# A change to a kernel

A Trainium2 kernel in raw Bass. Each change is traced through the code before it is run; then its result is given, and at the end why.

## The inputs

The reference program's inputs, by name, type and shape:

~~~text
L0_attn_X: float32 [1, 4096, 256]
L0_attn_Wq: float32 [256, 256]
L0_attn_bq: float32 [256]
L0_attn_Wk: float32 [256, 256]
L0_attn_bk: float32 [256]
L0_attn_Wv: float32 [256, 256]
L0_attn_bv: float32 [256]
L0_ffn_wqkv: float32 [2, 256, 1536]
L0_ffn_q_scale: float32 [2, 64]
L0_ffn_k_scale: float32 [2, 64]
L0_ffn_wo: float32 [2, 512, 256]
L0_ffn_ln_g: float32 [2, 256]
L0_ffn_ln_b: float32 [2, 256]
L0_ffn_w1: float32 [2, 256, 1364]
L0_ffn_b1: float32 [2, 1364]
L0_ffn_w2: float32 [2, 682, 256]
L0_ffn_b2: float32 [2, 256]
L0_c: float32 [1, 256]
L0_wmod: float32 [256, 1536]
L1_attn_W_Q: float32 [256, 256]
L1_attn_W_K: float32 [256, 256]
L1_attn_W_V: float32 [256, 256]
L1_attn_W_O: float32 [256, 256]
L1_ffn_gate_w: float32 [256, 8]
L1_ffn_w1: float32 [8, 256, 1024]
L1_ffn_w2: float32 [8, 1024, 256]
L1_c: float32 [1, 256]
L1_wmod: float32 [256, 1536]
~~~

## The kernel

This version passes the check below. Parts that the changes do not touch are left out, as marked.

~~~python
import math
from contextlib import ExitStack, contextmanager
import numpy as np
import concourse.bass as bass
from concourse import mybir
F32 = mybir.dt.float32
F16 = mybir.dt.float16
BF16 = mybir.dt.bfloat16
I32 = mybir.dt.int32
U32 = mybir.dt.uint32
ACT = mybir.ActivationFunctionType
ALU = mybir.AluOpType
AX = mybir.AxisListType
P = 128
N = 4096
# ... lines 16 to 18 left out
CHUNK = 512
# ... lines 20 to 23 left out
DEPTH, HEADS, DH, WINDOW = 2, 8, 64, 128
INNER = HEADS * DH
# ... lines 26 to 78 left out
def statistics_on_vector(dve, m, b, s):
    even, odd, sq_even, sq_odd = m.six[:, :, 1], m.six[:, :, 4], m.six[:, :, 2], m.six[:, :, 5]
    dve.tensor_tensor(b.half_gap[:, :], even, odd, ALU.subtract).then_inc(s["moments"], 1)
# ... lines 82 to 154 left out
def statistics_of_part(dve, m, b, s, n):
# ... lines 156 to 158 left out
    dve.tensor_tensor(b.half_gap[:, part], even, odd, ALU.subtract).then_inc(s["moments"], 1)
# ... lines 160 to 215 left out
def attention0_projections(nc, m, a):
    with ExitStack() as ctx:
# ... lines 218 to 221 left out
        bcol = {n: sb(f"b{n}", [P, KD]) for n in "qk"}
# ... lines 223 to 226 left out
        with stage(nc, "a0", "w_in", "normed", "turned", "ht", "mm", "high", "ev", "v", "v_high", "v_low") as (block, s):
            @block.sync
            def _(sp):
                for n in "qkv":
                    sp.dma_start(w[n][:, :, :], a[f"W{n}"].rearrange("(k p) e -> p k e", p=P)).then_inc(s["w_in"], 16)
                for n in "qk":
# ... lines 233 to 236 left out
            def _(dve):
                credit(dve, s["normed"], s["ev"], s["v"])
                def norm(c, u):
                    need(dve, s["turned"], KD * (c - 1))
                    for j in range(TPC):
                        t = c * TPC + j
                        n = dve.tensor_scalar(normed[:, u, j:j + 1, :], m.x[:, bass.ts(t, 1), :], m.mean[:, bass.ts(t, 1)],
                                              m.rstd[:, bass.ts(t, 1)], ALU.subtract, ALU.mult)
                    n.then_inc(s["normed"], 1)
                def outputs(c, u):
                    dve.wait_ge(s["w_in"], 16 * LOADS)
                    for n in range(2 * KD):
                        need(dve, s["high"], 2 * KD * c + n + 1)
                        to, b = (m.qt, bcol["q"]) if n < KD else (m.kt, bcol["k"])
                        dve.scalar_tensor_tensor(to[:, n % KD, 1, bass.ts(c, CHUNK)], m.ps[:, 2 + n, :], b[:, n % KD:n % KD + 1],
                                                 to[:, n % KD, 0, bass.ts(c, CHUNK)], ALU.add, ALU.subtract).then_inc(s["ev"], 1)
# ... lines 253 to 261 left out
                def high(c, u):
                    act.wait_ge(s["w_in"], 16 * LOADS)
                    for n in range(2 * KD):
                        need(act, s["mm"], 6 * c + n + 1)
                        to, b = (m.qt, bcol["q"]) if n < KD else (m.kt, bcol["k"])
                        act.activation(to[:, n % KD, 0, bass.ts(c, CHUNK)], m.ps[:, 2 + n, :], ACT.Identity,
                                       bias=b[:, n % KD:n % KD + 1]).then_inc(s["high"], 1)
                    for b in range(2):
                        need(act, s["v"], 2 * c + b + 1)
                        act.copy(m.v[:, bass.ts(c * 2 + b, 2), 0:D], v[:, b, :, :]).then_inc(s["v_high"], 1)
# ... lines 272 to 279 left out
            def _(pool):
                credit(pool, s["v_low"])
                pool.memset(m.v[:, :, D:D + V_ONES], 1.0)
                def low(c, u):
                    for b in range(2):
                        need(pool, s["v_high"], 2 * c + b + 1)
                        pool.tensor_tensor(m.v[:, bass.ts(c * 2 + b, 2), D + V_ONES:], v[:, b, :, :], m.v[:, bass.ts(c * 2 + b, 2), 0:D],
                                           ALU.subtract).then_inc(s["v_low"], 1)
                in_pairs(pool, CHUNKS, low)
            @block.tensor
            def _(pe):
# ... lines 291 to 298 left out
                def products(c, u):
                    pe.wait_ge(s["w_in"], 16 * LOADS)
                    need(pe, s["ht"], KD * (c + 1))
                    for n in range(2 * KD):
                        need(pe, s["ev"], 2 * KD * (c - 1) + n + 1)
                        o = n % KD
                        for k in range(KD):
                            mm = pe.matmul(m.ps[:, 2 + n, :], w["qk"[n // KD]][:, k, o * P:(o + 1) * P], ht[:, u, k, :],
# ... lines 307 to 323 left out
        self.layer, self.to, self.at, self.width, self.loads = layer, to, at, width, loads
# ... lines 325 to 343 left out
        to = whole[:, 0:2 * D].rearrange("p (k e) -> p k e", k=2)
# ... lines 345 to 356 left out
        to = whole[:, 0:PIECE].rearrange("p (k e) -> p k e", k=tiles)
# ... lines 358 to 360 left out
def attention0(nc, m, f):
    Q = 2 * P
# ... lines 363 to 365 left out
    RING, PARTS, SCORE_BANKS = 24, 4, 3
    OUT, TOP = 3, 7
    WIDE = D + V_ONES
    def after(eng, sem, n):
        if n > 0:
            eng.wait_ge(sem, n)
    with ExitStack() as ctx:
# ... lines 373 to 375 left out
        parts = sb("parts", [P, PARTS, 2, 2, Q], F16)
# ... lines 377 to 387 left out
        with stage(nc, "s0", "w_whole", "w_scaled", "w_high", "w_low", "w_free", "w_out", "ones", "scored", "copied", "max", "merged", "turned", "top", "lowered", "diagonal", "spread", "shift", "less", "exp", "high", "low", "pv",
                   "recip", "gated", "x") as (block, s):
            @block.gpsimd
            def _(pool):
                pool.memset(ones[:, :], 1.0).then_inc(s["ones"], 1)
                def split_piece(n):
# ... lines 394 to 400 left out
                    pool.tensor_tensor(split[:, 1, 0:width], whole[:, 0:width], split[:, 0, 0:width], ALU.subtract).then_inc(s["w_low"], 1)
# ... lines 402 to 423 left out
            def _(pe):
# ... lines 425 to 445 left out
                def weigh(n):
# ... lines 447 to 450 left out
                    for u in range(2):
                        out = m.ps[:, OUT + 2 * (b % 2) + u, :]
                        for t in range(2):
                            high, low = (parts[:, n % PARTS, part, t, u * P:(u + 1) * P] for part in range(2))
# ... lines 455 to 470 left out
            def _(act):
# ... lines 472 to 475 left out
                def take_shift(b):
                    act.wait_ge(s["spread"], b + 1)
                    after(act, s["less"], KEY_PAIRS * (b - 1))
                    act.copy(shift[:, b % 2, :], m.ps[:, TOP, Q:2 * Q]).then_inc(s["shift"], 1)
                def soften(n):
# ... lines 481 to 485 left out
                    act.copy(parts[:, n % PARTS, 0, :, :], now).then_inc(s["high"], 1)
                for n in range(STEPS + SOFT):
                    if n < STEPS:
                        copy(n)
                    if n % KEY_PAIRS == 2 and KEY_PAIRS < n <= STEPS + 2:
                        take_shift(n // KEY_PAIRS - 1)
# ... lines 492 to 494 left out
            def _(dve):
                def less(n):
# ... lines 497 to 499 left out
                    dve.tensor_tensor(now, now, shift[:, b % 2, :].unsqueeze(1).broadcast_to([P, 2, Q]), ALU.subtract).then_inc(s["less"], 1)
                def low(n):
                    dve.wait_ge(s["high"], n + 1)
                    dve.tensor_tensor(parts[:, n % PARTS, 1, :, :], ring[:, n % RING, :, :], parts[:, n % PARTS, 0, :, :],
                                      ALU.subtract).then_inc(s["low"], 1)
# ... lines 505 to 567 left out
def transformer_input(nc, m, f, next_c, next_wmod):
    NEG = -1e30
    FIRST, SLOTS = TPC, 3
    GATES_AFTER = 6
    with ExitStack() as ctx:
# ... lines 573 to 578 left out
        with stage(nc, "y0", "table_in", "attention_in", "zeroed", "selected", "spread", "minus", "normed", "scaled", "y", "rows_out", *MODULATION, *STATISTICS) as (block, s):
            parts = slice(0, FIRST), slice(FIRST, TILES)
# ... lines 581 to 608 left out
            def _(dve):
                statistics_on_vector(dve, m, b, s)
                replicate_on_vector(dve, b, s)
                for n, part in enumerate(parts):
# ... lines 613 to 623 left out
            def _(pool):
# ... lines 625 to 629 left out
                for part in parts:
# ... lines 631 to 647 left out
ROW_STATISTICS = "moments", "half", "shifted", "sums", "var", "rstd", "back"
EARLY_TILES = 24
ROW_PARTS = (0, EARLY_TILES), (EARLY_TILES, TILES)
def half_rows_on_vector(dve, m, s, n):
# ... lines 652 to 654 left out
    dve.tensor_tensor(gap, even, odd, ALU.subtract).then_inc(s["moments"], 1)
# ... lines 656 to 669 left out
def rows_on_vector(dve, m, s, n):
# ... lines 671 to 675 left out
    dve.tensor_tensor(mean, first, second, ALU.add).then_inc(s["sums"], 1)
    dve.tensor_tensor(gap, first, second, ALU.subtract).then_inc(s["sums"], 1)
    dve.tensor_tensor(rstd, m.sq[:, 0, part], m.moved[:, 1, part], ALU.add).then_inc(s["sums"], 1)
    dve.wait_ge(s["sums"], 3)
    dve.tensor_scalar(mean, mean, 0.5, None, ALU.mult).then_inc(s["sums"], 1)
    dve.tensor_scalar(rstd, rstd, 1.0 / D, LN_EPS, ALU.mult, ALU.add).then_inc(s["sums"], 1)
    dve.scalar_tensor_tensor(gap, gap, 0.25, gap, ALU.mult, ALU.mult).then_inc(s["sums"], 1)
    dve.wait_ge(s["sums"], 6)
# ... lines 684 to 701 left out
    for to, name in ((b.lng, "ln_g"), (b.lnb, "ln_b")):
# ... lines 703 to 708 left out
def local_attention(nc, m, b, f, layer):
    SCALE = 64.0
    TERMS = (0, 0), (0, 1), (1, 0)
    QK = 2 * INNER
    PAIRS = HEADS // 2
    ROUNDS = 2
    RING, SLOTS, EDGE = 6, 3, 16
    Q_BANK, K_BANK, V_BANK, FOUND, SCORE, OUT = 0, 1, 2, 3, 5, 7
# ... lines 717 to 722 left out
    with ExitStack() as ctx:
# ... lines 724 to 731 left out
        squares = sb("squares", [P, QK])
        straight = sb("straight", [P, 2, QK])
# ... lines 734 to 736 left out
        parts = sb("parts", [P, 2, 2, 2, INNER], F16)
# ... lines 738 to 748 left out
        def exists(w):
            return 0 <= w < TILES
# ... lines 751 to 753 left out
        def after(eng, sem, n):
            if n > 0:
                eng.wait_ge(sem, n)
# ... lines 757 to 760 left out
        with stage(nc, f"la{layer}", "mlp_in", "six", *ROW_STATISTICS, "consts", "y_high", "y_low", "y_even", "y_odd", "edge", "qk_mm", "v_mm", "table_even", "table_odd", "cs", "squares", "summed", "ss", "rnorm",
                   "rot", "added", "qk", "high", "low", "q_even", "q_odd", "k_even", "k_odd", "q_next", "k_before", "found", "top", "shift", "shift_t", "rows_even", "rows_odd",
# ... lines 763 to 765 left out
                if w >= 0:
                    eng.wait_ge(sems[w % 2], 16 * (w // 2 + 1))
            def rows_landed(eng, w):
                eng.wait_ge(rows_in[w % 2], 16 * (2 * (w // 2 + 1) - (w % 2 == 0)))
            @block.sync
            def _(sp):
                sp.wait_ge(s["consts"], 1)
                def turn_shift(w):
                    sp.wait_ge(s["shift"], w + 1)
                    sp.dma_start_transpose(shift_t[:, w % 2, :], shift[:, w % 2, :]).then_inc(s["shift_t"], 16)
                def turn_k(w):
                    sp.wait_ge(s["low"], w + 1)
                    after(sp, s["score"], ROUNDS * (w - SLOTS + 1))
                    after(sp, s["k_before"], w - SLOTS + 1)
                    sp.dma_start_transpose(kt[:, w % SLOTS, :, :, 1, :].rearrange("p a g t -> p (a g) t"),
                                           parts[:, w % 2, 1, :, :].rearrange("p a e -> p (a e)")).then_inc(k_in[w % 2], 16)
                def turn_q(w):
                    sp.dma_start_transpose(qt[:, w % SLOTS, :, :, 0, :].rearrange("p a g t -> p (a g) t"),
                                           parts[:, w % 2, 0, :, :].rearrange("p a e -> p (a e)")).then_inc(q_in[w % 2], 16)
                def place_shift(w):
                    sp.wait_ge(s["shift_t"], 16 * (w + 1))
                    after(sp, s["score"], ROUNDS * (w - 1))
                    for b in range(2):
                        if exists(w - b):
                            sp.dma_start(m.band[0:1, (w - b) % 2, :, b, :], shift_t[0:HEADS, w % 2, :]).then_inc(rows_in[w % 2], 16)
                def turn_y(w):
                    sp.wait_ge(s["y_low"], w + 1)
                    after(sp, s["v_mm"], w - RING + 2)
                    if w % RING == RING - 1:
                        after(sp, s["edge"], w // RING)
                    at = EDGE + w % RING * P
                    sp.dma_start_transpose(yt[:, :, :, at:at + P].rearrange("p a k t -> p (a k) t"),
                                           y_parts[:, w % 2, :, :].rearrange("p a d -> p (a d)")).then_inc(y_in[w % 2], 16)
                def load_table(w):
# ... lines 800 to 807 stand in the diff
                        turn_k(i + 2)
                        turn_q(i + 2)
                    if exists(i + 1):
                        place_shift(i + 1)
                    if exists(i + 6):
                        turn_y(i + 6)
                    if i == LOAD:
                        load_mlp(sp, m, b, f, layer, s["mlp_in"])
                    if i == DOWN:
                        move_down(sp, m, s, 0)
                    if i == UP:
                        move_up(sp, m, s, 0)
                run(step)
                sp.wait_ge(s["mlp_in"], 16 * MLP_LOADS)
                sp.wait_ge(s["back"], 32)
            @block.gpsimd
            def _(pool):
                pool.memset(yt[:, :, 1, EDGE - 1:EDGE], 0.0)
                pool.memset(shift[:, :, :], 0.0)
                pool.memset(ones[:, :], 1.0)
                pool.memset(m.moved[:, :, :], 0.0)
                pool.memset(m.next[:, :, :], 0.0)
                pool.memset(b.b1[:, :, MLP_TILES - 1:MLP_TILES], 0.0)
                pool.tensor_scalar(gain_rot[:, :, 0, :], gain[:, :, 1, :], -1.0, None, ALU.mult)
                pool.tensor_copy(gain_rot[:, :, 1, :], gain[:, :, 0, :]).then_inc(s["consts"], 1)
                pool.wait_ge(s["consts"], 1)
                def normalise(w):
                    pool.wait_ge(s["rnorm"], w + 1)
                    pool.wait_ge(s["added"], w + 1)
                    whole = straight[:, w % 2, :].rearrange("p (h d) -> p h d", d=DH)
                    pool.tensor_tensor(whole, whole, rnorm[:, :].unsqueeze(2).broadcast_to([P, 2 * HEADS, DH]), ALU.mult).then_inc(s["qk"], 1)
                def low_o(w):
                    pool.wait_ge(s["ot_high"], w + 1)
                    pool.tensor_tensor(ot[:, 1, :, :].rearrange("p g t -> p (g t)"), o[:, :, :].rearrange("p r t -> p (r t)"),
                                       ot[:, 0, :, :].rearrange("p g t -> p (g t)"), ALU.subtract).then_inc(s["ot_low"], 1)
                def tables(w):
                    landed(pool, table_in, w)
                    after(pool, s["rot"], w - 1)
                    for n, g in ((0, gain), (1, gain_rot)):
                        t = pool.tensor_tensor(cs[:, w % 2, n, :].rearrange("p (q h d) -> p q h d", q=2, h=2),
                                               table[:, w % 2, 2 * n:2 * n + 2, :]
                                               .unsqueeze(2).broadcast_to([P, 2, 2, HALF]), g[:, :, :, :], ALU.mult)
                    t.then_inc(s["cs"], 1)
                def edge(w):
                    landed(pool, y_in, w - 1)
                    pool.wait_ge(s["v_mm"], w - RING + 1)
                    last = EDGE + RING * P - 1
                    pool.tensor_copy(yt[:, :, 1, EDGE - 1:EDGE], yt[:, :, 1, last:last + 1]).then_inc(s["edge"], 1)
                def low_y(w):
                    pool.wait_ge(s["y_high"], w + 1)
                    pool.tensor_tensor(y_parts[:, w % 2, 1, :], m.y[:, w, :], y_parts[:, w % 2, 0, :], ALU.subtract).then_inc(s["y_low"], 1)
                def add(w):
                    pool.wait_ge(s["rot"], w + 1)
# ... lines 861 to 880 stand in the diff
            @block.tensor
            def _(pe):
                pe.wait_ge(s["consts"], 1)
                def find(w, r):
                    if r == 0:
                        landed(pe, q_in, w)
                        landed(pe, k_in, w)
                        after(pe, s["k_before"], w)
                    after(pe, s["top"], ROUNDS * w + r)
                    first = 0 if w else 1
                    for g in range(2):
                        for h in range(2):
                            mm = pe.matmul(m.ps[:, FOUND + h, g * 2 * P + first * P:(g + 1) * 2 * P],
                                           qt[rows(h), w % SLOTS, 0, 2 * r + g, 0, :],
                                           kt[rows(h), w % SLOTS, 0, 2 * r + g, first:2, :].rearrange("p b k -> p (b k)"),
                                           start=True, stop=True, skip_group_check=True)
                    mm.then_inc(s["found"], 1)
                def score(w, r):
                    rows_landed(pe, w)
                    blocks = 1
                    if exists(w + 1):
                        blocks = 2
                        rows_landed(pe, w + 1)
                        pe.wait_ge(s["q_next"], w + 1)
                    after(pe, s["exp"], ROUNDS * w + r)
                    for b in range(blocks):
                        for h in range(2):
                            out = m.ps[:, SCORE + h, :].rearrange("p (g b q) -> p g b q", g=2, b=2)[:, :, b, :]
                            first = head(r, h, 0)
                            pe.matmul(out, m.spread[:, b, :], m.band[:, w % 2, first:first + 2, b, :], start=(b == 0), stop=False, skip_group_check=True)
                    for g in range(2):
                        for i, (own, key) in enumerate(TERMS):
                            for h in range(2):
                                mm = pe.matmul(m.ps[:, SCORE + h, g * 2 * P:(g * 2 + blocks) * P], kt[rows(h), w % SLOTS, key, 2 * r + g, 1, :],
# ... lines 915 to 980 left out
            def _(act):
# ... lines 982 to 989 left out
                        act.activation(weights[:, w % 2, r, :, :, 0, :],
                                       m.ps[:, SCORE:SCORE + 2, :].rearrange("p h (g b q) -> p h g b q", g=2, b=2)[:, :, :, 0, :],
                                       ACT.Exp, scale=SOFTEN).then_inc(s["exp"], 1)
                def queries_for_before(w):
                    landed(act, q_in, w)
                    after(act, s["score"], ROUNDS * (w - SLOTS))
                    act.activation(qt[:, (w - 1) % SLOTS, :, :, 1, :], qt[:, w % SLOTS, :, :, 0, :], ACT.Copy, scale=m.rebase[:, w:w + 1]).then_inc(s["q_next"], 1)
                def keys_before(w):
                    landed(act, k_in, w - 1)
                    after(act, s["found"], ROUNDS * (w - SLOTS + 1))
                    act.activation(kt[:, w % SLOTS, :, :, 0, :], kt[:, (w - 1) % SLOTS, :, :, 1, :], ACT.Copy, scale=m.rebase[:, w:w + 1]).then_inc(s["k_before"], 1)
                def high_o(w):
                    act.wait_ge(s["o"], ROUNDS * (w + 1))
                    after(act, s["proj"], w)
                    act.copy(ot[:, 0, :, :].rearrange("p g t -> p (g t)"), o[:, :, :].rearrange("p r t -> p (r t)")).then_inc(s["ot_high"], 1)
                def high(w):
                    act.wait_ge(s["qk"], w + 1)
                    landed(act, q_in, w - 2)
                    landed(act, k_in, w - 2)
                    act.copy(parts[:, w % 2, :, 0, :], straight[:, w % 2, :].rearrange("p (n e) -> p n e", n=2)).then_inc(s["high"], 1)
                def square(w):
                    act.wait_ge(s["qk_mm"], 2 * w + 2)
                    after(act, s["summed"], w)
                    act.activation(squares[:, :], m.ps[:, Q_BANK:K_BANK + 1, :].rearrange("p b e -> p (b e)"), ACT.Square).then_inc(s["squares"], 1)
                def take_v(w):
                    act.wait_ge(s["v_mm"], w + 1)
                    after(act, s["pv"], ROUNDS * (w - SLOTS + 2))
                    act.activation(v[:, w % SLOTS, :], m.ps[:, V_BANK, :], ACT.Copy, scale=1 / SCALE).then_inc(s["v"], 1)
                def take_shift(w):
                    act.wait_ge(s["top"], ROUNDS * (w + 1))
                    after(act, s["shift_t"], 16 * (w - 1))
                    act.activation(shift[:, w % 2, 0:HEADS], top[:, w % 2, :], ACT.Copy, scale=-1.0).then_inc(s["shift"], 1)
                def high_y(w):
# ... lines 1023 to 1048 stand in the diff
                dve.wait_ge(s["consts"], 1)
                def find(w, r):
                    dve.wait_ge(s["found"], ROUNDS * w + r + 1)
                    after(dve, s["top"], ROUNDS * w + r)
                    after(dve, s["shift"], w - 1)
                    first = 0 if w else P
                    for g in range(2):
                        for h in range(2):
                            n = head(r, h, g)
                            t = dve.tensor_tensor_reduce(masked[:, h, g, first:2 * P], m.ps[:, FOUND + h, g * 2 * P + first:(g + 1) * 2 * P], near[:, first:2 * P],
                                                         1.0, -3e38, ALU.add, ALU.max, top[:, w % 2, n:n + 1])
# ... lines 1060 to 1067 stand in the diff
                    after(dve, s["added"], w)
                    after(dve, s["low"], w - 1)
                    qk = m.ps[:, Q_BANK:K_BANK + 1, :].rearrange("p b (h d) -> p b h d", d=DH)
                    to = straight[:, w % 2, :].rearrange("p (b h d) -> p b h d", b=2, d=DH)
                    to_crossed = crossed[:, :].rearrange("p (b h d) -> p b h d", b=2, d=DH)
                    cos, sin = (cs[:, w % 2, n, :].rearrange("p (b d) -> p b d", b=2).unsqueeze(2) for n in range(2))
                    dve.tensor_tensor(to, qk, cos.broadcast_to([P, 2, HEADS, DH]), ALU.mult)
                    for half in range(2):
                        here, there = slice(half * HALF, (half + 1) * HALF), slice((1 - half) * HALF, (2 - half) * HALF)
                        t = dve.tensor_tensor(to_crossed[:, :, :, here], qk[:, :, :, there],
# ... lines 1078 to 1083 stand in the diff
                    dve.tensor_scalar(ss[:, :], ss[:, :], 1e-24 * SCALE ** 2, None, ALU.max).then_inc(s["ss"], 1)
                def divide(w, r):
                    dve.wait_ge(s["pv"], ROUNDS * w + r + 1)
                    after(dve, s["ot_low"], w)
                    dve.reciprocal(rtotal[:, :], m.ps[:, OUT, 2 * P:3 * P]).then_inc(s["recip"], 1)
                    dve.wait_ge(s["recip"], ROUNDS * w + r + 1)
                    dve.tensor_tensor(o[:, r, :].rearrange("p (d q) -> p d q", d=2), m.ps[:, OUT, 0:2 * P].rearrange("p (d q) -> p d q", d=2),
                                      rtotal[:, :].unsqueeze(1).broadcast_to([P, 2, P]), ALU.mult).then_inc(s["o"], 1)
                def residual(w):
                    dve.wait_ge(s["proj"], w + 1)
                    y = m.y[:, w, :]
                    dve.scalar_tensor_tensor(y, m.ps[:, V_BANK, 0:D], 1 / SCALE, y, ALU.mult, ALU.add).then_inc(s["y"], 1)
                def halves(w):
                    dve.wait_ge(s["y"], w + 1)
                    for h in range(2):
                        n = dve.bn_stats(m.y_six[:, h, w, :], m.y[:, w, h * P:(h + 1) * P])
                    n.then_inc(s["six"], 1)
                def step(i):
                    if exists(i + 2):
# ... lines 1103 to 1112 stand in the diff
                        divide(i - 1, 1)
                    if exists(i + 2):
                        find(i + 2, 0)
                    if exists(i + 4):
                        rotate(i + 4)
                    if exists(i + 2):
                        find(i + 2, 1)
                    if i == HALF_ROWS:
                        dve.wait_ge(s["six"], EARLY_TILES)
                        half_rows_on_vector(dve, m, s, 0)
                    if i == ROWS:
                        rows_on_vector(dve, m, s, 0)
                run(step)
                dve.wait_ge(s["mlp_in"], 16 * MLP_LOADS)
                dve.tensor_scalar(b.b1_scaled[:, :], b.b1[:, 0, :], WEIGHT_SCALE, None, ALU.mult)
def gated_mlp(nc, m, b, a, layer, masks):
    SCALE = MLP_SCALE
    TERMS = (0, 0), (0, 1), (1, 0)
    ET = MLP_TILES
    TURN_AT = ET - 4
    NORMED_BY = {1: 0, 2: 1, 4: 2, 5: 3}
    REST = HID - (ET - 1) * P
    W2_LOADS = 4
    sizes = [min(P, HID - e * P) for e in range(ET)]
    low_rest = slice(REST_AT, REST_AT + REST)
    def gate_rows(e):
        return low_rest if e == ET - 1 else slice(0, P)
    last = layer == DEPTH - 1
    with ExitStack() as ctx:
        def sb(name, shape, dt=F32):
            return ctx.enter_context(nc.sbuf_tensor(f"gm{layer}_{name}", shape, dt))
        normed = sb("normed", [P, 2, TPC, D])
        ht_whole = sb("ht_whole", [P, 2, KD, CHUNK + 4])
        ht = sb("ht", [P, 2, 2, KD, CHUNK], F16)
# ... lines 1147 to 1152 left out
        after = statistics_buffers(nc, ctx, "gm") if last else None
        with stage(nc, f"gm{layer}", "weighted", "x", "consts", *(f"x_{n}" for n in STATISTICS), "next_in", "w2_in", "minus", "first", *ROW_STATISTICS, "zeroed", "before", "normed", "turned", "ht_whole", "ht_high", "ht", "a_mm", "g_mm", "gelu",
# ... lines 1155 to 1161 left out
            def exists(c):
                return not isinstance(c, int) or c < CHUNKS
# ... lines 1164 to 1193 left out
            def _(dve):
                credit(dve, s["normed"], s["ht"], s["hid_whole"], s["hid"], s["y"])
                def norm(c, u, rows=range(TPC)):
                    need(dve, s["turned"], KD * (c - 1))
                    for j in rows:
                        t = bass.ts(c * TPC + j, 1)
                        for h, (mean, rstd) in enumerate(((m.own[:, 0, :], m.own[:, 1, :]), (m.next[:, 0, :], m.next[:, 1, :]))):
                            n = dve.tensor_scalar(normed[:, u, j:j + 1, h * P:(h + 1) * P], m.y[:, t, h * P:(h + 1) * P],
                                                  mean[:, t], rstd[:, t], ALU.subtract, ALU.mult)
                    if TPC - 1 in rows:
                        n.then_inc(s["normed"], 1)
                def ht_low(c, u):
                    need(dve, s["a_mm"], ET * (c - 1))
                    for k in range(KD):
                        need(dve, s["ht_high"], KD * c + k + 1)
                        dve.tensor_tensor(ht[:, u, 1, k, :], ht_whole[:, u, k, 0:CHUNK], ht[:, u, 0, k, :], ALU.subtract).then_inc(s["ht"], 1)
                def gate(c, u, between=None):
                    if exists(c + 2):
                        dve.wait_ge(s["back"], 32)
                    def low(e):
# ... lines 1214 to 1216 left out
                        dve.scalar_tensor_tensor(to, hid_whole[rows, e % 2, :], 1 / SCALE, hid[rows, u, 0, e, :],
                                                 ALU.mult, ALU.subtract).then_inc(s["hid"], 1)
# ... lines 1219 to 1322 left out
                    def high(e):
                        need(act, s["hid_whole"], ET * c + e + 1)
                        rows = slice(0, sizes[e])
                        act.activation(hid[rows, u, 0, e, :], hid_whole[rows, e % 2, :], ACT.Copy, scale=1 / SCALE).then_inc(s["hid_high"], 1)
# ... lines 1327 to 1408 left out
def load_keys(sp, m, c, loaded):
    for half in range(2):
        for part in range(KEY_PARTS):
            row = half * ROWS + part * L1_DH
            sp.dma_start(m.keys[row:row + L1_DH, :, c * CHUNK:(c + 1) * CHUNK],
                         m.qk[1, part % 2, :, c * CHUNK:(c + 1) * CHUNK]
                         .rearrange("(d pair two) t -> two d pair t", d=L1_DH, two=2)[half]).then_inc(loaded, 16)
def load_queries(sp, m, b, place, loaded):
    j = CHUNK_ORDER[place]
    for half in range(2):
        for n, part in enumerate((0, 0, 1)):
            row = half * ROWS + n * L1_DH
            sp.dma_start(b.q[row:row + L1_DH, place % 2, :, :],
                         m.qk[0, part, :, j * CHUNK:(j + 1) * CHUNK]
                         .rearrange("(d pair two) t -> two d pair t", d=L1_DH, two=2)[half]).then_inc(loaded, 16)
def attention1_projections(nc, m, a, b):
    OUTS = 2 * KD
    HP = P // 2
    STORES = 2
    with ExitStack() as ctx:
# ... lines 1429 to 1434 left out
        straight = sb("straight", [P, OUTS, CHUNK])
        crossed = sb("crossed", [P, 2, CHUNK])
        parts = sb("parts", [P, OUTS, 2, CHUNK], F16)
        minus = sb("minus", [P, TILES])
        ones16 = b.q[0:SHIFT_ROWS, 0, 0, :]
        with stage(nc, "a1", "w_in", "modb_in", "table_even", "table_odd", "ones", "ones16", "q_in", "minus", "normed", "turned", "ht", "mm", "v_mm", "rot", "sum", "high", "low", "v", "out_0", "out_1", "out_2", "out_3", "ones_in", "keys_in") as (block, s):
            table_in, parts_out = (s["table_even"], s["table_odd"]), [s[f"out_{n}"] for n in range(OUTS)]
            @block.sync
            def _(sp):
# ... lines 1444 to 1451 left out
                def store(c, u):
                    for n in range(OUTS):
                        for part, made in enumerate((s["high"], s["low"])):
                            need(sp, made, OUTS * c + n + 1)
                            rows = m.qk[n // KD, part, :, :].rearrange("(d i h) t -> i d h t", d=L1_DH, i=KD)[n % KD]
                            sp.dma_start(rows[:, :, bass.ts(c, CHUNK)], parts[:, n, part, :]).then_inc(parts_out[n], 16)
# ... lines 1458 to 1474 left out
            def _(pool):
# ... lines 1476 to 1482 left out
                def add(c, u):
                    for n in range(OUTS):
                        need(pool, s["rot"], OUTS * c + n + 1)
                        pool.tensor_tensor(straight[:, n, :], straight[:, n, :], crossed[:, n % 2, :], ALU.add).then_inc(s["sum"], 1)
                ahead_in_pairs(pool, CHUNKS, load, add)
            @block.vector
            def _(dve):
                credit(dve, s["rot"], s["low"])
                dve.scalar_tensor_tensor(minus[:, :], m.mean[:, :], -1.0, m.rstd[:, :], ALU.mult, ALU.mult).then_inc(s["minus"], 1)
                def rotate(c, u):
                    dve.wait_ge(table_in[u], (c - u) * 8 + 16)
                    def low(n):
                        need(dve, s["high"], OUTS * c + n + 1)
                        dve.tensor_tensor(parts[:, n, 1, :], straight[:, n, :], parts[:, n, 0, :], ALU.subtract).then_inc(s["low"], 1)
                    for n in range(OUTS):
# ... lines 1498 to 1500 left out
                        dve.scalar_tensor_tensor(straight[:, n, :], m.ps[:, 2 + n, :], scale, table[:, u, 0, :], ALU.mult, ALU.mult)
# ... lines 1502 to 1512 left out
            def _(act):
# ... lines 1514 to 1528 left out
                def high(c, u, norm_ahead=None):
                    for n in range(OUTS):
                        if norm_ahead and n == KD:
                            norm_ahead()
                        need(act, s["sum"], OUTS * c + n + 1)
                        need(act, parts_out[n], 16 * STORES * c)
                        act.copy(parts[:, n, 0, :], straight[:, n, :]).then_inc(s["high"], 1)
                    for b in range(2):
                        need(act, s["v_mm"], 2 * c + b + 1)
                        act.copy(m.v17[:, bass.ts(c * 2 + b, 2), :, 0:L1_DH],
                                 m.ps[:, 6 + b, :].rearrange("p (j h d) -> p j h d", j=2, d=L1_DH)).then_inc(s["v"], 1)
# ... lines 1540 to 1591 left out
    low, high = slice(0, ROWS), slice(ROWS, P)
# ... lines 1593 to 1654 left out
def attention1(nc, m, b):
    OUT, TURN = 6, 7
    SLOTS = 3
# ... lines 1658 to 1668 left out
    with ExitStack() as ctx:
# ... lines 1670 to 1679 left out
        with stage(nc, "at", *(f"keys_{c}" for c in late), "q_even", "q_odd", "found", "max", "top", "shift_high", "shift", "top_t", "shift_t", "rows_in", "score", "exp", "pv", "o_t", "o_turned",
# ... lines 1681 to 1866 left out
            def _(pool):
                for u in range(len(UNITS)):
# ... lines 1869 to 1874 left out
                    pool.tensor_tensor(low, minus_top[:, u % 2, :], high, ALU.subtract).then_inc(s["shift"], 1)
TE = TILES * EXPERTS
SLOT_TILES = TOPK // P
def output_and_scores(nc, m, a):
    SLOTS = 3
    EARLY = 6
    O_BANK, OUT_BANK, H_BANK, SCORES_BANK, PROBS_BANK = 0, 2, 4, 6, 7
    PARTS = range(0, EARLY), range(EARLY, CHUNKS)
# ... lines 1883 to 1890 left out
    with ExitStack() as ctx:
# ... lines 1892 to 1904 left out
        parts = sb("parts", [P, SLOTS, TPC, 2, D], F16)
        scores = room(2, CHUNK)
        with stage(nc, "os", "wo_in", "gate_in", "o_turned", "ot", "out", "gated", "x", "six", "moments", "var", "rstd", "minus", "normed", "scaled", "h",
# ... lines 1908 to 1911 left out
            def exists(c):
                return 0 <= c < CHUNKS
            @block.sync
            def _(sp):
                sp.dma_start(wo[:, :, :], a["WO"].rearrange("(k p) e -> p k e", p=P)).then_inc(s["wo_in"], 16)
                sp.dma_start(gate_w[:, :, :], a["L1_ffn_gate_w"].rearrange("(k p) e -> p k e", p=P)).then_inc(s["gate_in"], 16)
                for c in range(CHUNKS):
                    sp.wait_ge(s["h_low"], c + 1)
                    sp.dma_start(m.h[c * CHUNK:(c + 1) * CHUNK, 0:D].rearrange("(t p) d -> p t d", p=P),
                                 parts[:, c % SLOTS, :, :, :].rearrange("p t a d -> p t (a d)").bitcast(F32)).then_inc(h_out[c % SLOTS], 16)
# ... lines 1922 to 1979 left out
            def _(act):
# ... lines 1981 to 1985 left out
                        act.copy(ot[:, c % 2, k, :], m.ps[:, O_BANK + k, :]).then_inc(s["ot"], 1)
                def normalise(c):
                    act.wait_ge(s["minus"], c + 1)
                    if c >= SLOTS:
                        act.wait_ge(s["h_turned"], KD * (c - SLOTS + 1))
                        act.wait_ge(s["h_low"], c - SLOTS + 1)
                    for j in range(TPC):
                        t = c * TPC + j
                        n = act.activation(h[:, c % SLOTS, j, :], m.x[:, t, :], ACT.Identity, bias=minus[:, t:t + 1], scale=m.rstd[:, t:t + 1])
                    n.then_inc(s["normed"], 1)
                def take_h(c):
                    if c >= 2:
                        act.wait_ge(s["scores_t"], c - 1)
                    for k in range(KD):
                        act.wait_ge(s["h_turned"], KD * c + k + 1)
                        act.copy(ht[:, c % 2, k, :], m.ps[:, H_BANK + k, :]).then_inc(s["ht"], 1)
                def high(c):
                    act.wait_ge(s["h"], c + 1)
                    if c >= SLOTS:
                        act.wait_ge(h_out[c % SLOTS], 16 * (c // SLOTS))
                    act.copy(parts[:, c % SLOTS, :, 0, :], h[:, c % SLOTS, :, :]).then_inc(s["h_high"], 1)
                def take_scores(c):
                    act.wait_ge(s["scores_t"], c + 1)
                    if c >= 2:
                        act.wait_ge(s["turned"], c - 1)
                    act.copy(scores[0:EXPERTS, c % 2, :], m.ps[0:EXPERTS, SCORES_BANK, :]).then_inc(s["scores"], 1)
                take_o(0)
                take_o(1)
                for i in range(CHUNKS + 3):
                    if exists(i - 1):
                        normalise(i - 1)
                    if exists(i - 3):
                        take_scores(i - 3)
# ... lines 2019 to 2026 stand in the diff
                    act.activation(probs, probs, ACT.Exp).then_inc(s["exp"], 1)
            @block.vector
            def _(dve):
                def gate(c):
                    if c >= 2:
                        dve.wait_ge(s["x"], c - 1)
                    for half in range(2):
                        dve.wait_ge(s["out"], 2 * c + half + 1)
                        dve.tensor_tensor(gated[:, c % 2, 2 * half:2 * half + 2, :], m.ps[:, OUT_BANK + half, :].rearrange("p (t d) -> p t d", d=D),
                                          m.modb[:, 2:3, :].broadcast_to([P, 2, D]), ALU.mult).then_inc(s["gated"], 1)
                def residual(c):
                    dve.wait_ge(s["gated"], 2 * c + 2)
                    dve.tensor_tensor(m.x[:, tiles[c], :], m.x[:, tiles[c], :], gated[:, c % 2, :, :], ALU.add).then_inc(s["x"], 1)
                def statistics(c):
                    part = tiles[c]
                    dve.wait_ge(s["x"], c + 1)
                    for j in range(TPC):
                        n = dve.bn_stats(m.six[:, c * TPC + j, :], m.x[:, c * TPC + j, :])
                    n.then_inc(s["six"], 1)
                    dve.wait_ge(s["six"], c + 1)
                    even, odd, sq_even, sq_odd = (m.six[:, part, i] for i in (1, 4, 2, 5))
                    dve.tensor_tensor(half_gap[:, part], even, odd, ALU.subtract)
                    dve.tensor_tensor(var[:, part], sq_even, sq_odd, ALU.add)
                    dve.tensor_tensor(m.mean[:, part], even, odd, ALU.add).then_inc(s["moments"], 1)
                    dve.wait_ge(s["moments"], 3 * c + 1)
                    dve.tensor_scalar(var[:, part], var[:, part], 1.0 / D, LN_EPS, ALU.mult, ALU.add)
                    dve.scalar_tensor_tensor(half_gap[:, part], half_gap[:, part], 0.25, half_gap[:, part], ALU.mult, ALU.mult).then_inc(s["moments"], 1)
                    dve.tensor_scalar(m.mean[:, part], m.mean[:, part], -0.5, None, ALU.mult).then_inc(s["moments"], 1)
                    dve.wait_ge(s["moments"], 3 * c + 2)
                    dve.tensor_tensor(m.rstd[:, part], var[:, part], half_gap[:, part], ALU.add).then_inc(s["var"], 1)
                def modulate(c):
                    now = h[:, c % SLOTS, :, :]
                    dve.wait_ge(s["normed"], c + 1)
# ... lines 2060 to 2062 left out
                def softmax(n):
# ... lines 2064 to 2070 left out
                    dve.tensor_tensor(probs, in_bank[n][:, now, :], top[:, now].unsqueeze(2).broadcast_to(shape), ALU.subtract).then_inc(s["less"], 1)
# ... lines 2072 to 2087 left out
            def _(pool):
                def low(c):
                    pool.wait_ge(s["h_high"], c + 1)
                    pool.tensor_tensor(parts[:, c % SLOTS, :, 1, :], h[:, c % SLOTS, :, :], parts[:, c % SLOTS, :, 0, :], ALU.subtract).then_inc(s["h_low"], 1)
# ... lines 2092 to 2104 left out
def expert_buffers(nc, ctx):
# ... lines 2106 to 2112 left out
    b.parts = [lambda u, i: b.w1[:, u, i, :, :].rearrange("p k f -> p (k f)"), lambda u, i: b.w2[:, u, i, :, :].rearrange("p f d -> p (f d)")]
# ... lines 2114 to 2117 left out
def choose_tokens(nc, m, b, a):
# ... lines 2119 to 2128 left out
    with ExitStack() as ctx:
# ... lines 2130 to 2161 left out
        with stage(nc, "ct", "w_in", "w_high", "w_low", "zero", "cleared", "zeroed", "ones", "lanes", "masks", "probs_out", "split", "digit", "trial", "hits", "sum", "count", "kept", "bound",
# ... lines 2163 to 2197 left out
            def _(act):
                act.wait_ge(s["w_in"], 32)
                for w in range(2):
                    act.activation(b.parts[w](0, 0), b.whole[:, w, :], ACT.Copy, scale=EXPERT_SCALE).then_inc(s["w_high"], 1)
# ... lines 2202 to 2236 left out
            def _(dve):
# ... lines 2238 to 2246 left out
                def low_weights(w, columns):
                    dve.wait_ge(s["w_high"], w + 1)
                    dve.scalar_tensor_tensor(b.parts[w](0, 1)[:, columns], b.whole[:, w, columns], EXPERT_SCALE, b.parts[w](0, 0)[:, columns],
                                             ALU.mult, ALU.subtract).then_inc(s["w_low"], 1)
# ... lines 2251 to 2310 left out
def experts(nc, m, b, a):
# ... lines 2312 to 2315 left out
    with ExitStack() as ctx:
# ... lines 2317 to 2326 left out
        with stage(nc, "ex", "w_in", "w_high", "w_low", "which", "h_even_0", "h_even_1", "h_odd_0", "h_odd_1", "ht", "up", "gelu",
                   "hid_high", "hid", "gate", "down", "y", "added", "summed", "issue") as (block, s):
            h_in = (s["h_even_0"], s["h_even_1"]), (s["h_odd_0"], s["h_odd_1"])
            def exists(e):
                return not isinstance(e, int) or e < EXPERTS
# ... lines 2332 to 2354 left out
            def _(act):
# ... lines 2356 to 2359 left out
                def split(e, u):
# ... lines 2361 to 2363 left out
                    for w in range(2):
                        act.activation(b.parts[w](u, 0), b.whole[:, w, :], ACT.Copy, scale=SCALE).then_inc(s["w_high"], 1)
# ... lines 2366 to 2442 left out
            def _(dve):
                credit(dve, s["w_low"], s["hid"], s["gate"], s["y"])
                def split(e, u):
                    for w in range(2):
                        need(dve, s["w_high"], 2 * (e - 1) + w + 1)
                        dve.scalar_tensor_tensor(b.parts[w](u, 1), b.whole[:, w, :], SCALE, b.parts[w](u, 0), ALU.mult, ALU.subtract).then_inc(s["w_low"], 1)
                def low(e, x, between=None):
                    n = e * HALVES + x
                    for f in range(FT):
                        need(dve, s["hid_high"], FT * n + f + 1)
                        dve.tensor_tensor(hid[:, x, 1, f, :], hid_whole[:, f % 2, :], hid[:, x, 0, f, :], ALU.subtract).then_inc(s["hid"], 1)
# ... lines 2454 to 2550 left out
def program(nc, a, out):
    m = Memory()
    with ExitStack() as ctx:
# ... lines 2554 to 2602 left out
        m.qk = nc.dram_tensor("qk_parts", [2, 2, D, N], F16).ap()
# ... lines 2604 to 2632 left out
~~~

## The check

Each version is built for the chip and then run in the instruction-level simulator with its race detector on. The run must end, and the outputs must be finite and agree with the reference within bounds. A version can fail by a data race, a semaphore race, a deadlock, NaN or inf, wrong values, a read of memory that it has not written, or a refusal by the build. The simulator fills memory that was never written with NaN and refuses most reads of bytes that still belong to an earlier tile. The race detector takes semaphore waits and drains, with what follows from them, as order. Queue order serves between TensorE's matmuls and transposes, except in the row-tile case below; on another engine it does not order a compute instruction's write after an earlier compute instruction's read, whatever the distance. It also counts as data races, when nothing orders them, two engines on one PSUM bank and 32-partition quadrant, reads included; two matmuls from different row tiles of one tiling mode into one bank and quadrant; and two Pool instructions in which different Q7 cores both read or both write the same 16 partitions, the cores being counted from each operand's start partition. A wait on an engine's compute instruction covers its earlier compute instructions. Most reads of SBUF or PSUM bytes last written under another tensor's name are refused, padding included.

## Change 1, to the kernel above

~~~diff
--- before.py
+++ after.py
@@ -800,8 +800,8 @@
                     after(sp, s["cs"], w - 1)
                     sp.dma_start(table[:, w % 2, :, :], f["rotary"][w * P:(w + 1) * P, :, :]).then_inc(table_in[w % 2], 16)
                 def step(i):
-                    if exists(i + 5):
-                        load_table(i + 5)
+                    if exists(i + 6):
+                        load_table(i + 6)
                     if exists(i + 1):
                         turn_shift(i + 1)
                     if exists(i + 2):
@@ -861,20 +861,23 @@
                     pool.tensor_tensor(straight[:, w % 2, :], straight[:, w % 2, :], crossed[:, :], ALU.add).then_inc(s["added"], 1)
                 def norms(w):
                     pool.wait_ge(s["ss"], w + 1)
+                    after(pool, s["qk"], w)
                     pool.tensor_tensor(rnorm[:, :], ss[:, :], m.minus_half[:, 0:2 * HEADS], ALU.pow).then_inc(s["rnorm"], 1)
                 def step(i):
-                    if exists(i + 4):
-                        tables(i + 4)
+                    if exists(i + 7):
+                        low_y(i + 7)
                     if exists(i + 5) and i + 5 and (i + 5) % RING == 0:
                         edge(i + 5)
                     if exists(i + 3):
                         add(i + 3)
-                        norms(i + 3)
+                    if exists(i + 5):
+                        tables(i + 5)
+                    if exists(i + 3):
                         normalise(i + 3)
                     if exists(i - 1):
                         low_o(i - 1)
-                    if exists(i + 6):
-                        low_y(i + 6)
+                    if exists(i + 4):
+                        norms(i + 4)
                     if i == POWER:
                         rows_on_gpsimd(pool, m, s, 0)
                 run(step)
@@ -1023,26 +1026,26 @@
                     landed(act, y_in, w - 2)
                     act.copy(y_parts[:, w % 2, 0, :], m.y[:, w, :]).then_inc(s["y_high"], 1)
                 def step(i):
+                    if exists(i + 1):
+                        take_shift(i + 1)
                     if exists(i - 1):
                         soften(i - 1, 1)
+                    if exists(i + 7):
+                        high_y(i + 7)
                     if exists(i + 4):
                         square(i + 4)
-                    if exists(i + 7):
-                        high_y(i + 7)
-                    if exists(i + 3) and i + 3:
-                        keys_before(i + 3)
+                    if exists(i + 2) and i + 2:
+                        queries_for_before(i + 2)
                     if exists(i):
                         soften(i, 0)
                     if exists(i - 1):
                         high_o(i - 1)
+                    if exists(i + 3):
+                        high(i + 3)
                     if exists(i + 1):
                         take_v(i + 1)
-                    if exists(i + 3):
-                        high(i + 3)
-                    if exists(i + 2):
-                        take_shift(i + 2)
-                    if exists(i + 2) and i + 2:
-                        queries_for_before(i + 2)
+                    if exists(i + 3) and i + 3:
+                        keys_before(i + 3)
                 run(step)
             @block.vector
             def _(dve):
@@ -1060,8 +1063,8 @@
                     t.then_inc(s["top"], 1)
                 def low(w):
                     dve.wait_ge(s["high"], w + 1)
-                    dve.scalar_tensor_tensor(parts[:, w % 2, :, 1, :], straight[:, w % 2, :].rearrange("p (n e) -> p n e", n=2), 1.0, parts[:, w % 2, :, 0, :],
-                                             ALU.mult, ALU.subtract).then_inc(s["low"], 1)
+                    dve.tensor_tensor(parts[:, w % 2, :, 1, :], straight[:, w % 2, :].rearrange("p (n e) -> p n e", n=2), parts[:, w % 2, :, 0, :],
+                                      ALU.subtract).then_inc(s["low"], 1)
                 def rotate(w):
                     dve.wait_ge(s["squares"], w + 1)
                     dve.wait_ge(s["cs"], w + 1)
@@ -1078,6 +1081,7 @@
                                               sin[:, :, :, here].broadcast_to([P, 2, HEADS, HALF]), ALU.mult)
                     t.then_inc(s["rot"], 1)
                 def sums(w):
+                    dve.wait_ge(s["squares"], w + 1)
                     after(dve, s["rnorm"], w)
                     dve.tensor_reduce(ss[:, :], squares[:, :].rearrange("p (h d) -> p h d", d=DH), AX.X, ALU.add).then_inc(s["summed"], 1)
                     dve.wait_ge(s["summed"], w + 1)
@@ -1103,10 +1107,10 @@
                         low(i + 2)
                     if exists(i - 1):
                         divide(i - 1, 0)
-                    if exists(i + 3):
-                        sums(i + 3)
                     if exists(i - 3):
                         halves(i - 3)
+                    if exists(i + 4):
+                        sums(i + 4)
                     if exists(i - 2):
                         residual(i - 2)
                     if exists(i - 1):
@@ -2019,8 +2023,8 @@
                     if exists(i + 2):
                         take_o(i + 2)
                     if exists(i - 2):
+                        take_h(i - 2)
                         high(i - 2)
-                        take_h(i - 2)
                 for n, part in enumerate(PARTS):
                     probs = m.probs[:, part.start * TPC:part.stop * TPC, :]
                     act.wait_ge(s["less"], n + 1)
~~~

### Trace

1. Hunks in diff order.
 - SP: `load_table(i + 6)` replaces `i + 5`; touches `table[w % 2]`, `table_in`, `cs`.
 - Pool: `norms` gains `after(pool, s["qk"], w)`. The step becomes `low_y(i+7)`, `edge(i+5)`, `add(i+3)`, `tables(i+5)`, `normalise(i+3)`, `low_o(i-1)`, `norms(i+4)`.
 - ACT: `take_shift(i+1)` goes first, `queries_for_before(i+2)` before `soften(i, 0)`, `high(i+3)` before `take_v(i+1)`, `keys_before(i+3)` last, `high_y` before `square`.
 - DVE: `low` becomes a `tensor_tensor` subtract; `sums` gains a `squares` wait and runs as `sums(i+4)` after `halves(i-3)`.
 - `output_and_scores`: ACT calls `take_h(i-2)` before `high(i-2)`.

2. Tables. `load_table(w)` waits `after(sp, s["cs"], w - 1)`, so `tables(w-2)` has read that slot. `tables(w)` waits `landed(pool, table_in, w)` and `after(pool, s["rot"], w - 1)`, so `rotate(w-2)` has read `cs[w % 2]`.
 - First trips: load 0 at i=-6, `tables(0)` at i=-5, `rotate(0)` at i=-4.
 - At i=10, SP loads 16 and needs cs 15, from `tables(14)` in Pool step 9. Pool `tables(15)` needs rot 14, from `rotate(13)` in DVE step 9.
 - At the end `exists` cuts each off at TILES. `load_table(w+2)` follows `tables(w)`, which saw load w land, so the increments do not mix.

3. `rnorm` and `ss` are single buffers. Can `norms(w)` overwrite `rnorm` while `normalise(w-1)` reads it?
 - Formerly DVE `low(i+2)`, which waits on ACT `high` and hence `qk`, preceded `sums(i+3)`. That cover is gone with `sums(i+4)`, since `low(i+2)` covers only `normalise(i+2)`.
 - The new `after(pool, s["qk"], w)` demands qk ≥ w, so `normalise(w-1)` is complete. At w=0 it is skipped and nothing has read.
 - `normalise(w)` waits rnorm w+1. `sums(w)` waits rnorm w, so `norms(w-1)` has read `ss`. Both directions are ordered.

4. `squares`. `sums(i+4)` now precedes `rotate(i+4)`, which used to supply the squares wait. The line `dve.wait_ge(s["squares"], w + 1)` replaces it. `square(w)` waits `summed` w, so overwriting follows the reduction. `rotate` still waits squares, so ACT and DVE do not meet in Q_BANK or K_BANK.

5. `take_shift` and the transposed shift. `turn_shift(w)` overwrites `shift_t[w % 2]` with only `s["shift"]` ≥ w+1 as its wait. What orders it after the `place_shift(w-2)` DMAs that read that slot?
 - `take_shift(w)` is at the head of ACT step w-1, after `soften(w-2, 0)` of ACT step w-2. That needs `score(w-2, 0)`, which does `rows_landed(pe, w)` for its own window w-2. With w=7, `soften(5,0)` precedes `take_shift(7)`, and rows 5 have landed.
 - The waits of `soften` are in left-out lines, but it reads the score banks, and its count is what `score` requires. The move shifts `take_shift` only over the step boundary, so it stays behind the same soften.
 - `shift[w % 2]` is guarded by `after(act, s["shift_t"], 16 * (w - 1))`. `turn_shift(w-1)` is issued after `place_shift(w-2)` has waited 16*(w-1), so mixed DMA counts cannot meet that wait early.
 - `top[w % 2]`: DVE `find(i+2)` waits shift i+1, made by `take_shift(i)` in ACT step i-1.

6. `queries_for_before(w)` writes `qt[(w-1)%3, …, 1]`. It waits score 2*(w-3), so `score(w-4)`, the slot's former reader, is done.
 - Now w=i+2 sits before `soften(i,0)`; does it block itself? It needs q_in(i+2): SP `turn_q(i+2)` follows `turn_shift(i+1)`, fed by the head of this ACT step, then `turn_k(i+2)`, needing `low(i+2)` (first in DVE step i, fed by `high(i+2)` of ACT step i-1), score ≥ 2i and k_before ≥ i.
 - Score 2i means `score(i-1,1)`, which needs exp from `soften(i-1,0)` in ACT step i-1. No cycle.
 - `turn_q(w+3)` over its source follows `score(w)` through the `turn_k` wait before it.

7. `keys_before(i+3)` last: it waits k_in(i+2) and found 2*(i+1), so `find(i)` has read block 0 of the slot. `turn_k` over its source waits k_before. DVE consumes `find(i+2)` in step i, requiring k_before i+2, from ACT step i-1. PE's own step is left out.

8. `high(i+3)` before `take_v(i+1)`: it waits qk i+4. Pool step i needs y_high(i+7) (third in ACT step i), `rot(i+3)` (DVE step i-1), table i+5 (SP step i-1), and `norms(i+3)` (Pool step i-1). None waits for `take_v(i+1)`. `take_v` waits pv 2i, whose last exp is `soften(i-1,1)`, earlier on ACT.
 - `low_y(i+7)` at the Pool head: `high_y(i+7)` waits y_in(i+5), turned in SP step i-1; that landing also means `low_y(i+5)` is finished. The `y_parts` slot is free.

9. DVE progress. `sums(i+4)` now needs `square(i+4)`, behind `soften(i-1,1)` and `high_y` on ACT, and qk_mm 2*(i+4)+2 from PE.
 - Could PE put that projection behind something waiting for a later DVE act of step i, such as `find(i+2,0)`? The PE step lies in left-out lines. The old `rotate(i+4)` needed the same projection within step i, though after `find(i+2,0)`.
 - The printed lines show no cycle: projection i+4 into Q_BANK depends, by its bank, on `rotate(i+3)` of step i-1. `high_o(i-1)` needs `divide(i-1,1)`, behind `sums(i+4)`, and `square(i+4)` comes earlier on ACT. This remains the chief uncertainty.
 - `halves(i-3)` needs y from `residual(i-3)`, DVE step i-1.

10. `low` operands: [P,2,512] fp32 minus [P,2,512] fp16 to fp16, all in SBUF starting at partition 0. The multiplier was 1.0, so the values are unchanged. The Trainium skill's hang over two SBUF inputs in different quadrants does not arise.

11. `take_h` before `high`: `take_h(c)` waits scores_t c-1 and h_turned; neither visibly uses `h_high`. `high(c)` keeps its h and h_out waits, and `h_low` still guards the reuse of `h` in `normalise`. For c=4 (i=6), scores_t 3 belongs to chunk 2, whose predecessor's scores were taken by i=4. No cycle appears.

12. Weighing: every removed cover has a new wait. The riskiest new access is the `rnorm` write in `norms(i+4)`, closed by `after(pool, s["qk"], w)`; next is `sums`, closed by its `squares` wait. The residual risk is a deadlock through the unseen PE order. The forecast is a pass.

Verdict before the run: it passes the check (chance of passing: 77 in 100).

### Result

The version passed the check. It also gave the right result on a Trainium2 chip.

## Why change 1 passed

A near version read memory that it had not written, or went out of bounds:

~~~text
RuntimeError: Attempt to read data for sbuf tensor la0_squares (id: 87) accessed memory that's potentially conflicting with
  - y0_sign (line 106, 
~~~

From that version to this one:

~~~diff
--- before.py
+++ after.py
@@ -862,4 +862,5 @@
                 def norms(w):
                     pool.wait_ge(s["ss"], w + 1)
+                    after(pool, s["qk"], w)
                     pool.tensor_tensor(rnorm[:, :], ss[:, :], m.minus_half[:, 0:2 * HEADS], ALU.pow).then_inc(s["rnorm"], 1)
                 def step(i):
@@ -1081,4 +1082,5 @@
                     t.then_inc(s["rot"], 1)
                 def sums(w):
+                    dve.wait_ge(s["squares"], w + 1)
                     after(dve, s["rnorm"], w)
                     dve.tensor_reduce(ss[:, :], squares[:, :].rearrange("p (h d) -> p h d", d=DH), AX.X, ALU.add).then_inc(s["summed"], 1)
~~~

The place most exposed is `sums`, moved from `sums(i + 3)` to `sums(i + 4)`. In a DVE step it now stands before `rotate(i + 4)`, whose `dve.wait_ge(s["squares"], w + 1)` used to have run one step earlier for the same window. Without a wait of its own, the first `tensor_reduce` can read `squares` before ACT's `square(0)` has written it. The new `dve.wait_ge(s["squares"], w + 1)` in `sums` closes this.

The near version lacks that line and the one in `norms`. Its message names a read of `la0_squares` over bytes that still belong to `y0_sign`, an earlier tensor: `squares` had not yet been written under its own name. That fits the missing `squares` wait; `sums` is the printed reader of `squares`. The rule, that most reads of bytes last written under another tensor's name are refused, comes from the check and the message.

The second line, `after(pool, s["qk"], w)`, keeps `norms(w)` from overwriting the single `rnorm` buffer before `normalise(w - 1)` has read it. In the kernel before the change, `low(i + 2)` ahead of `sums(i + 3)` in the DVE step gave that order. The near version stopped at the read, so its message shows nothing about `rnorm`; that fault alone was not run.

The trace in hindsight. The forecast was right. Step 4 decided it: the `squares` wait in `sums` replaces the one `rotate` used to supply, and step 3 closes `rnorm` with `after(pool, s["qk"], w)`. Step 12 ranks `rnorm` as riskiest and `sums` next; the near run's message concerns `squares`.

Step 5 rests on the waits of `soften`, and step 9 on PE's step, both left out. The pass settles in the simulator the deadlock doubt of step 9, and no race was reported at the `shift_t` slots of step 5; the correct chip run agrees with both.

To carry over. When a consumer is moved ahead of another instruction on its own engine, check whether that instruction's waits were what ordered the consumer after its producer, and whether the move also removes cover from a single buffer further down the chain.
